# Reordering of the projection, softmax and route-normalisation steps on the Vector and Scalar engines in the attention block

A Trainium2 kernel in raw Bass, reviewed for correctness before it was run.

## The reference

~~~python
import numpy as np
import jax
import jax.numpy as jnp
def _softmax(x, axis=-1):
    return jax.nn.softmax(x, axis=axis)
def _gelu(x):
    return jax.nn.gelu(x, approximate=True)
def _silu(x):
    return jax.nn.silu(x)
def _sigmoid(x):
    return jax.nn.sigmoid(x)
def _layernorm(x, axis=-1, eps=1e-05):
    m = jnp.mean(x, axis=axis, keepdims=True)
    v = jnp.var(x, axis=axis, keepdims=True)
    return (x - m) / jnp.sqrt(v + eps)
def _scatter_add(tgt, idx, src, axis=0):
    return tgt.at[idx].add(src)
def _segment_sum(src, seg, n):
    return jax.ops.segment_sum(src, seg, n)
kernel_name = 'mk_hybrid_d1_jaxref_r8_69a1b1'
def setup_inputs(seed: int=0):
    np.random.seed(seed)
    _w = jnp.asarray
    def _L0_attn_a_setup():
        import jax, jax.numpy as jnp
        import numpy as np
        B, T, D = (4, 256, 128)
        H = 4
        K = D // H
        V = D // H
        M = 64
        GATE_LOGIT_NORMALIZER = 8.0
        NORM_EPS = 1e-05
        def _swish(x):
            return x * jax.nn.sigmoid(x)
        def _gsa_recurrence(q, k, v, s, g, scale):
            b, t, h, dk = q.shape
            dv = v.shape[-1]
            m = s.shape[-1]
            def step(carry, inp):
                hk, hv = carry
                q_t, k_t, v_t, s_t, g_t = inp
                ge = jnp.exp(g_t)
                hk = hk * ge[:, :, None, :] + k_t[..., :, None] * s_t[..., None, :]
                logits = jnp.einsum('bhk,bhkm->bhm', q_t * scale, hk)
                p = jax.nn.softmax(logits, axis=-1)
                hv = hv * ge[..., :, None] + s_t[..., :, None] * v_t[..., None, :]
                o_t = jnp.einsum('bhm,bhmv->bhv', p, hv)
                return ((hk, hv), o_t)
            init = (jnp.zeros((b, h, dk, m), q.dtype), jnp.zeros((b, h, m, dv), q.dtype))
            xs = tuple((jnp.moveaxis(a, 1, 0) for a in (q, k, v, s, g)))
            _, o = jax.lax.scan(step, init, xs)
            return jnp.moveaxis(o, 0, 1)
        key = jax.random.key(seed)
        ks = jax.random.split(key, 6)
        sc = lambda n: 1.0 / np.sqrt(n)
        return {'x': jax.random.normal(ks[0], (B, T, D), jnp.float32), 'Wq': jax.random.normal(ks[1], (D, H * K), jnp.float32) * sc(D), 'Wk': jax.random.normal(ks[2], (D, H * K), jnp.float32) * sc(D), 'Wv': jax.random.normal(ks[3], (D, H * V), jnp.float32) * sc(D), 'Wf': jax.random.normal(ks[4], (D, H * M), jnp.float32) * sc(D), 'g_norm_w': jnp.ones((V,), jnp.float32), 'Wo': jax.random.normal(ks[5], (H * V, D), jnp.float32) * sc(H * V)}
    _L0_attn_a_in = _L0_attn_a_setup()
    def _L0_attn_b_setup():
        import math
        import jax, jax.numpy as jnp
        import numpy as np
        D_MODEL = 128
        D_STATE = 64
        BATCH = 8
        SEQLEN = 256
        def _reference_tuple_inner(x, log_Lam_real, Lam_imag, B_real, B_imag, C_real, C_imag, D, log_dt, W_out, b_out):
            B, L, H = x.shape
            N = log_Lam_real.shape[0]
            dt = jnp.exp(log_dt)
            Lam_r = -jnp.exp(log_Lam_real)
            mag = jnp.exp(Lam_r * dt)
            Lbar_r = mag * jnp.cos(Lam_imag * dt)
            Lbar_i = mag * jnp.sin(Lam_imag * dt)
            Bu_r = jnp.einsum('blh,nh->bln', x, dt * B_real)
            Bu_i = jnp.einsum('blh,nh->bln', x, dt * B_imag)
            def step(carry, bu):
                sr, si = carry
                bur, bui = bu
                nr = Lbar_r * sr - Lbar_i * si + bur
                ni = Lbar_r * si + Lbar_i * sr + bui
                return ((nr, ni), (nr, ni))
            sr0 = jnp.zeros((B, N), dtype=x.dtype)
            si0 = jnp.zeros((B, N), dtype=x.dtype)
            (sr, si), (SR, SI) = jax.lax.scan(step, (sr0, si0), (jnp.swapaxes(Bu_r, 0, 1), jnp.swapaxes(Bu_i, 0, 1)))
            y = jnp.einsum('lbn,hn->blh', SR, C_real) - jnp.einsum('lbn,hn->blh', SI, C_imag) + D * x
            out = y @ W_out.T + b_out
            return (out, (sr, si))
        key = jax.random.key(seed)
        ks = jax.random.split(key, 8)
        x = jax.random.normal(ks[0], (BATCH, SEQLEN, D_MODEL), dtype=jnp.float32)
        log_Lam_real = jnp.log(0.5 * jnp.ones((D_STATE,), dtype=jnp.float32))
        Lam_imag = math.pi * jnp.arange(D_STATE, dtype=jnp.float32)
        B_real = 0.02 * jax.random.normal(ks[1], (D_STATE, D_MODEL), dtype=jnp.float32)
        B_imag = 0.02 * jax.random.normal(ks[2], (D_STATE, D_MODEL), dtype=jnp.float32)
        C_real = 0.02 * jax.random.normal(ks[3], (D_MODEL, D_STATE), dtype=jnp.float32)
        C_imag = 0.02 * jax.random.normal(ks[4], (D_MODEL, D_STATE), dtype=jnp.float32)
        Dp = jnp.ones((D_MODEL,), dtype=jnp.float32)
        log_dt = jnp.zeros((1,), dtype=jnp.float32)
        W_out = 0.02 * jax.random.normal(ks[5], (D_MODEL, D_MODEL), dtype=jnp.float32)
        b_out = jnp.zeros((D_MODEL,), dtype=jnp.float32)
        return {'x': x, 'log_Lam_real': log_Lam_real, 'Lam_imag': Lam_imag, 'B_real': B_real, 'B_imag': B_imag, 'C_real': C_real, 'C_imag': C_imag, 'D': Dp, 'log_dt': log_dt, 'W_out': W_out, 'b_out': b_out}
    _L0_attn_b_in = _L0_attn_b_setup()
    def _L0_ffn_setup():
        import jax, jax.numpy as jnp
        import numpy as np
        D_MODEL = 128
        D_FF = 512
        NUM_EXPERTS = 8
        TOP_K = 2
        BATCH = 4
        SEQ = 256
        key = jax.random.key(seed)
        ks = jax.random.split(key, 8)
        s = 0.02
        x = jax.random.normal(ks[0], (BATCH, SEQ, D_MODEL), dtype=jnp.float32)
        router_w = jax.random.normal(ks[1], (D_MODEL, NUM_EXPERTS), dtype=jnp.float32) * s
        router_b = jnp.zeros((NUM_EXPERTS,), dtype=jnp.float32)
        W1 = jax.random.normal(ks[2], (NUM_EXPERTS, D_MODEL, D_FF), dtype=jnp.float32) * s
        b1 = jnp.zeros((NUM_EXPERTS, D_FF), dtype=jnp.float32)
        W2 = jax.random.normal(ks[3], (NUM_EXPERTS, D_FF, D_MODEL), dtype=jnp.float32) * s
        b2 = jnp.zeros((NUM_EXPERTS, D_MODEL), dtype=jnp.float32)
        return {'x': x, 'router_w': router_w, 'router_b': router_b, 'W1': W1, 'b1': b1, 'W2': W2, 'b2': b2}
    _L0_ffn_in = _L0_ffn_setup()
    _d = {'L0_attn_a_x': _L0_attn_a_in['x'], 'L0_attn_a_Wq': _L0_attn_a_in['Wq'], 'L0_attn_a_Wk': _L0_attn_a_in['Wk'], 'L0_attn_a_Wv': _L0_attn_a_in['Wv'], 'L0_attn_a_Wf': _L0_attn_a_in['Wf'], 'L0_attn_a_g_norm_w': _L0_attn_a_in['g_norm_w'], 'L0_attn_a_Wo': _L0_attn_a_in['Wo'], 'L0_attn_b_log_Lam_real': _L0_attn_b_in['log_Lam_real'], 'L0_attn_b_Lam_imag': _L0_attn_b_in['Lam_imag'], 'L0_attn_b_B_real': _L0_attn_b_in['B_real'], 'L0_attn_b_B_imag': _L0_attn_b_in['B_imag'], 'L0_attn_b_C_real': _L0_attn_b_in['C_real'], 'L0_attn_b_C_imag': _L0_attn_b_in['C_imag'], 'L0_attn_b_D': _L0_attn_b_in['D'], 'L0_attn_b_log_dt': _L0_attn_b_in['log_dt'], 'L0_attn_b_W_out': _L0_attn_b_in['W_out'], 'L0_attn_b_b_out': _L0_attn_b_in['b_out'], 'L0_ffn_router_w': _L0_ffn_in['router_w'], 'L0_ffn_router_b': _L0_ffn_in['router_b'], 'L0_ffn_W1': _L0_ffn_in['W1'], 'L0_ffn_b1': _L0_ffn_in['b1'], 'L0_ffn_W2': _L0_ffn_in['W2'], 'L0_ffn_b2': _L0_ffn_in['b2']}
    _x0 = _d['L0_attn_a_x']
    _d['L0_attn_a_x'] = jax.random.normal(jax.random.fold_in(jax.random.key(seed), 1), (2, 1024, 128), dtype=_x0.dtype)
    del _x0
    return _d
def reference(L0_attn_a_x, L0_attn_a_Wq, L0_attn_a_Wk, L0_attn_a_Wv, L0_attn_a_Wf, L0_attn_a_g_norm_w, L0_attn_a_Wo, L0_attn_b_log_Lam_real, L0_attn_b_Lam_imag, L0_attn_b_B_real, L0_attn_b_B_imag, L0_attn_b_C_real, L0_attn_b_C_imag, L0_attn_b_D, L0_attn_b_log_dt, L0_attn_b_W_out, L0_attn_b_b_out, L0_ffn_router_w, L0_ffn_router_b, L0_ffn_W1, L0_ffn_b1, L0_ffn_W2, L0_ffn_b2):
    def _L0_attn_a_ref(x, Wq, Wk, Wv, Wf, g_norm_w, Wo):
        import jax, jax.numpy as jnp
        import numpy as np
        B, T, D = (4, 256, 128)
        H = 4
        K = D // H
        V = D // H
        M = 64
        GATE_LOGIT_NORMALIZER = 8.0
        NORM_EPS = 1e-05
        def _swish(x):
            return x * jax.nn.sigmoid(x)
        def _gsa_recurrence(q, k, v, s, g, scale):
            b, t, h, dk = q.shape
            dv = v.shape[-1]
            m = s.shape[-1]
            def step(carry, inp):
                hk, hv = carry
                q_t, k_t, v_t, s_t, g_t = inp
                ge = jnp.exp(g_t)
                hk = hk * ge[:, :, None, :] + k_t[..., :, None] * s_t[..., None, :]
                logits = jnp.einsum('bhk,bhkm->bhm', q_t * scale, hk)
                p = jax.nn.softmax(logits, axis=-1)
                hv = hv * ge[..., :, None] + s_t[..., :, None] * v_t[..., None, :]
                o_t = jnp.einsum('bhm,bhmv->bhv', p, hv)
                return ((hk, hv), o_t)
            init = (jnp.zeros((b, h, dk, m), q.dtype), jnp.zeros((b, h, m, dv), q.dtype))
            xs = tuple((jnp.moveaxis(a, 1, 0) for a in (q, k, v, s, g)))
            _, o = jax.lax.scan(step, init, xs)
            return jnp.moveaxis(o, 0, 1)
        b, t, d = x.shape
        q = _swish((x @ Wq).reshape(b, t, H, K))
        k = _swish((x @ Wk).reshape(b, t, H, K))
        v = (x @ Wv).reshape(b, t, H, V)
        f = jax.nn.log_sigmoid((x @ Wf).reshape(b, t, H, M)) / GATE_LOGIT_NORMALIZER
        s = 1.0 - jnp.exp(f)
        o = _gsa_recurrence(q, k, v, s, f, scale=K ** (-0.5))
        o = o * jax.lax.rsqrt(jnp.mean(o * o, axis=-1, keepdims=True) + NORM_EPS) * g_norm_w
        return o.reshape(b, t, H * V) @ Wo
    def _L0_attn_b_ref(x, log_Lam_real, Lam_imag, B_real, B_imag, C_real, C_imag, D, log_dt, W_out, b_out):
        import math
        import jax, jax.numpy as jnp
        import numpy as np
        D_MODEL = 128
        D_STATE = 64
        BATCH = 8
        SEQLEN = 256
        def _reference_tuple_inner(x, log_Lam_real, Lam_imag, B_real, B_imag, C_real, C_imag, D, log_dt, W_out, b_out):
            B, L, H = x.shape
            N = log_Lam_real.shape[0]
            dt = jnp.exp(log_dt)
            Lam_r = -jnp.exp(log_Lam_real)
            mag = jnp.exp(Lam_r * dt)
            Lbar_r = mag * jnp.cos(Lam_imag * dt)
            Lbar_i = mag * jnp.sin(Lam_imag * dt)
            Bu_r = jnp.einsum('blh,nh->bln', x, dt * B_real)
            Bu_i = jnp.einsum('blh,nh->bln', x, dt * B_imag)
            def step(carry, bu):
                sr, si = carry
                bur, bui = bu
                nr = Lbar_r * sr - Lbar_i * si + bur
                ni = Lbar_r * si + Lbar_i * sr + bui
                return ((nr, ni), (nr, ni))
            sr0 = jnp.zeros((B, N), dtype=x.dtype)
            si0 = jnp.zeros((B, N), dtype=x.dtype)
            (sr, si), (SR, SI) = jax.lax.scan(step, (sr0, si0), (jnp.swapaxes(Bu_r, 0, 1), jnp.swapaxes(Bu_i, 0, 1)))
            y = jnp.einsum('lbn,hn->blh', SR, C_real) - jnp.einsum('lbn,hn->blh', SI, C_imag) + D * x
            out = y @ W_out.T + b_out
            return (out, (sr, si))
        return _reference_tuple_inner(x, log_Lam_real, Lam_imag, B_real, B_imag, C_real, C_imag, D, log_dt, W_out, b_out)[0]
    def _L0_ffn_ref(x, router_w, router_b, W1, b1, W2, b2):
        import jax, jax.numpy as jnp
        import numpy as np
        D_MODEL = 128
        D_FF = 512
        NUM_EXPERTS = 8
        TOP_K = 2
        BATCH = 4
        SEQ = 256
        logits = jnp.einsum('bsd,de->bse', x, router_w) + router_b
        topk_scores, topk_idx = jax.lax.top_k(logits, TOP_K)
        topk_gates = jax.nn.softmax(topk_scores, axis=-1)
        onehot = jax.nn.one_hot(topk_idx, NUM_EXPERTS, dtype=x.dtype)
        combine = jnp.einsum('bsk,bske->bse', topk_gates, onehot)
        combine_e = jnp.moveaxis(combine, -1, 0)
        def expert_step(acc, params):
            w1, bb1, w2, bb2, c = params
            h = jax.nn.relu(jnp.einsum('bsd,df->bsf', x, w1) + bb1)
            y = jnp.einsum('bsf,fd->bsd', h, w2) + bb2
            return (acc + y * c[..., None], None)
        out, _ = jax.lax.scan(expert_step, jnp.zeros_like(x), (W1, b1, W2, b2, combine_e))
        return out
    x = L0_attn_a_x
    x = x + _L0_attn_a_ref(_layernorm(x, axis=-1), L0_attn_a_Wq, L0_attn_a_Wk, L0_attn_a_Wv, L0_attn_a_Wf, L0_attn_a_g_norm_w, L0_attn_a_Wo)
    x = x + _L0_ffn_ref(_layernorm(x, axis=-1), L0_ffn_router_w, L0_ffn_router_b, L0_ffn_W1, L0_ffn_b1, L0_ffn_W2, L0_ffn_b2)
    x = x + _L0_attn_b_ref(_layernorm(x, axis=-1), L0_attn_b_log_Lam_real, L0_attn_b_Lam_imag, L0_attn_b_B_real, L0_attn_b_B_imag, L0_attn_b_C_real, L0_attn_b_C_imag, L0_attn_b_D, L0_attn_b_log_dt, L0_attn_b_W_out, L0_attn_b_b_out)
    x = x + _L0_ffn_ref(_layernorm(x, axis=-1), L0_ffn_router_w, L0_ffn_router_b, L0_ffn_W1, L0_ffn_b1, L0_ffn_W2, L0_ffn_b2)
    return x
_drawn_inputs = setup_inputs
def setup_inputs(seed=0):
    import zlib
    import numpy as np
    out = dict(_drawn_inputs(seed))
    spreads = {'L0_attn_a_g_norm_w': (1.0, 0.2),
     'L0_attn_b_log_Lam_real': (-0.6931471824645996, 0.6),
     'L0_attn_b_D': (1.0, 0.599),
     'L0_attn_b_b_out': (0.0, 0.1),
     'L0_ffn_router_b': (0.0, 0.1),
     'L0_ffn_b1': (0.0, 0.281),
     'L0_ffn_b2': (0.0, 0.1)}
    factors = {'L0_attn_a_Wq': 5.49,
     'L0_attn_a_Wk': 5.035,
     'L0_attn_b_Lam_imag': 64.0,
     'L0_attn_b_B_real': 5.828,
     'L0_attn_b_B_imag': 5.936,
     'L0_attn_b_C_real': 5.871,
     'L0_attn_b_C_imag': 5.958}
    for name, (base, spread) in spreads.items():
        noise = np.random.default_rng([zlib.crc32(name.encode()), seed]).standard_normal(out[name].shape)
        drawn = base * np.exp(spread * noise) if base else spread * noise
        out[name] = jnp.asarray(drawn.astype(out[name].dtype))
    for name, factor in factors.items():
        out[name] = (out[name] * factor).astype(out[name].dtype)
    return out
~~~

## The kernel before

This version passed the check below.

Parts that the change does not touch are left out, as marked.

~~~python
from contextlib import ExitStack
import numpy as np
import concourse.bass as bass
from concourse import mybir
F32 = mybir.dt.float32
U32 = mybir.dt.uint32
I32 = mybir.dt.int32
ALU = mybir.AluOpType
ACT = mybir.ActivationFunctionType
AX_X = mybir.AxisListType.X
P = 128
B = 2
T = 1024
D = 128
H = 4
K = D // H
M = 64
C = 64
NCHUNK = T // C
NPAIR = NCHUNK // 2
GATE_NORM = 8.0
EPS = 1e-5
E = 8
FF = 512
FB = FF // P
N = 64
NTILE = B * T * 2 // P + E
GROUP = 4
NGROUP = NTILE // GROUP
REGION = B * T + P
SPARE = E * REGION - (NTILE - E) * P
ROWS = E * REGION + E * P
LN_MAX = float(2 ** 60)
# ... lines 34 to 36 left out
ROUND = 12582912.0
LEVELS = 10
ANGLES_AT = 14
LATE = 4 + 3 + 1 + E + 2 + 2 * E
class Names:
    pass
def constants():
    p = np.arange(P)
    b, t = p // C, p % C
    same = b[:, None] == b[None, :]
    mid = t <= C // 2 - 1
    cols = {
        "ident": np.eye(P),
        "cum": -1 / GATE_NORM * same * ((t[:, None] <= t[None, :]) * 1.0 - mid[:, None] * 1.0),
        "causal": (t[:, None] <= np.arange(C)[None, :]) * 1.0,
        "spans": -1 / GATE_NORM * np.stack([(b == 0) & ~mid, (b == 0) & mid, (b == 1) & ~mid, (b == 1) & mid], 1),
        "earlier": (p[:, None] < p[None, :]) * 1.0,
        "ones": np.ones((P, P)),
        "experts": np.tile(np.arange(E), (P, 1)),
        "base": np.tile(np.arange(E) * REGION, (P, 1)),
        "tiles": np.tile(np.arange(NTILE), (P, 1)),
        "tile_rows": np.tile(np.arange(NTILE) * P, (P, 1)),
        "digits": np.tile(float(E) ** (np.arange(NTILE + GROUP) % GROUP), (P, 1)),
        "powers": np.tile(2.0 ** np.arange(LEVELS), (P, 1)),
        "sign": np.where(p < N, 1.0, -1.0)[:, None],
    }
    at, where = 0, {}
# ... lines 64 to 86 left out
FIRST, LAST = Pair(0, 0, 0), Pair(NPAIR - 1, (NPAIR - 1) // 2, (NPAIR - 1) % 2)
def is_first(pair):
    return isinstance(pair.n, int) and pair.n == 0
def is_last(pair):
    return isinstance(pair.n, int) and pair.n == NPAIR - 1
def semaphores(ctx, nc, prefix, names):
    sems = [nc.alloc_semaphore(name=prefix + n) for n in names.split()]
    ctx.callback(nc.clear_and_free_semaphores, sems)
    return sems
def memory(ctx, nc):
    def sb(name, *free, dt=F32):
        return ctx.enter_context(nc.sbuf_tensor(name, [P, *free], dt))
# ... lines 99 to 103 left out
    m.psum = ctx.enter_context(nc.psum_tensor("banks", [P, 8, 512], F32))
# ... lines 105 to 146 left out
def zero_padded_operands(ctx, nc):
    def sb2(name, *free):
        return [ctx.enter_context(nc.sbuf_tensor(f"{name}{i}", [P, *free], F32)) for i in range(2)]
# ... lines 150 to 152 left out
    z.pt = ctx.enter_context(nc.sbuf_tensor("weights_t", [P, 2, 2, 2, P], F32))
    return z
def setup(nc, m, a, dram, z, loads):
    with ExitStack() as ctx:
# ... lines 157 to 159 left out
        th = ctx.enter_context(nc.sbuf_tensor("su_theta", [P, 2], F32))
        ang = ctx.enter_context(nc.sbuf_tensor("su_angles", [P, LEVELS], F32))
        turns = ctx.enter_context(nc.sbuf_tensor("su_turns", [P, LEVELS], F32))
        half = ctx.enter_context(nc.sbuf_tensor("su_half_sine", [P, LEVELS], F32))
        eL = ctx.enter_context(nc.sbuf_tensor("su_decay_rate", [P, 2], F32))
        stats = ctx.enter_context(nc.sbuf_tensor("su_stats", [P, NCHUNK, 6], F32))
# ... lines 166 to 178 left out
        def _(dve):
# ... lines 180 to 189 left out
            def within_half_turn(x, k):
                own(nc.vector.tensor_scalar(k, x, float(1 / (2 * np.pi)), ROUND, ALU.mult, ALU.add))
                own(nc.vector.tensor_scalar(k, k, -ROUND, None, ALU.add))
                for part in (TWO_PI_1, TWO_PI_2, TWO_PI_3):
                    own(nc.vector.scalar_tensor_tensor(x, k, -part, x, ALU.mult, ALU.add))
            within_half_turn(th[:, 0:1], th[:, 1:2])
            dve.wait_ge(loads.const, 16)
            own(nc.vector.tensor_scalar(ang[:], m.c["powers"], th[:, 0:1], None, ALU.mult))
            within_half_turn(ang[:], turns[:])
            own(nc.vector.tensor_scalar(ang[:], ang[:], 3.1415925, -3.1415925, ALU.min, ALU.max))
            assert count[0] == ANGLES_AT
            dve.wait_ge(loads.x, 16 * B)
# ... lines 202 to 208 left out
            dve.wait_ge(s.moments, 1)
            nc.vector.tensor_scalar(m.rstd[:], m.moments[:, :, 1], EPS, None, ALU.add).then_inc(s.moments, 1)
            dve.wait_ge(loads.attn, 16 * (7 + H))
            own(nc.vector.tensor_scalar(m.w_o[:], m.w_o[:], m.g_norm[:], None, ALU.mult))
            for kind, w in enumerate((m.w_q[:], m.w_zkv[:, 256:384])):
                for e in range(2):
# ... lines 215 to 219 left out
            own(nc.vector.tensor_scalar(m.turn_cos[:], m.turn_cos[:], -2.0, 1.0, ALU.mult, ALU.add))
            own(nc.vector.tensor_scalar(m.mag[:], m.mag[:], eL[:, 1:2], None, ALU.mult))
        @block.scalar
        def _(act):
# ... lines 224 to 255 left out
def rotation_tables(nc, pool, m, s, product, product2):
# ... lines 257 to 264 left out
    for k in range(LEVELS):
        n = 2 ** k
        old, new = slice(0, n), slice(n, 2 * n)
        c, d = m.turn_cos[:, k:k + 1], m.turn_sin[:, k:k + 1]
        v.tensor_scalar(product[:, old], m.sin[:, old], d, None, ALU.mult)
        v.tensor_scalar(product2[:, old], m.cos[:, old], d, None, ALU.mult)
        v.tensor_scalar(m.cos[:, new], m.cos[:, old], c, None, ALU.mult)
        own(v.tensor_scalar(m.sin[:, new], m.sin[:, old], c, None, ALU.mult))
        v.tensor_tensor(m.cos[:, new], m.cos[:, new], product[:, old], ALU.subtract)
        own(v.tensor_tensor(m.sin[:, new], m.sin[:, new], product2[:, old], ALU.add))
    own(v.tensor_scalar(m.sin[:], m.sin[:], m.c["sign"], None, ALU.mult))
def late_setup(nc, m, loads):
    with ExitStack() as ctx:
# ... lines 278 to 284 left out
        def _(dve):
            dve.wait_ge(loads.late, 16 * LATE)
            nc.vector.tensor_scalar(m.b_in[:], m.b_in[:], m.lam[:, 3:4], None, ALU.mult).then_inc(s.dve, 1)
            nc.vector.tensor_copy(m.c_mats[:, 192:256], m.c_mats[:, 0:64])
            nc.vector.tensor_scalar(m.c_mats[:, 128:192], m.c_mats[:, 64:128], -1.0, None, ALU.mult).then_inc(s.dve, 1)
            dve.wait_ge(s.dve, 2)
            nc.vector.tensor_scalar(m.c_mats[:, 64:128], m.c_mats[:, 64:128], -1.0, None, ALU.mult).then_inc(s.dve, 1)
            dve.wait_ge(s.pe, 1)
            nc.vector.tensor_copy(m.b_in_t[:], m.bank[0][:, 0:128])
# ... lines 294 to 296 left out
            dve.wait_ge(s.dve, 4)
            nc.vector.tensor_scalar(m.out_x[:], m.w_out_t[:], m.d_col[:], None, ALU.mult)
            nc.vector.tensor_copy(m.b1[:], m.bank[2][:, 0:E * FB])
            dve.wait_ge(s.pe, 2)
# ... lines 301 to 321 left out
class Route:
    def __init__(self, ctx, nc, m, a, dram, prefix):
        def sb(name, *free, dt=F32):
            return ctx.enter_context(nc.sbuf_tensor(prefix + name, [P, *free], dt))
# ... lines 326 to 374 left out
    def vector_norm(self, dve, n):
# ... lines 376 to 385 left out
        wait(dve, s.mv, (n.n + 1) * 2)
        nc.vector.tensor_scalar(ln.ve[:], ln.mv[:, :, 1], EPS, None, ALU.add).then_inc(s.var_eps, 1)
    def gpsimd_norm(self, pool, n, minus_half):
        wait(pool, self.s.var_eps, n.n + 1)
        wait(pool, self.s.xn, n.n)
        self.nc.gpsimd.tensor_tensor(self.ln.rstd[:], self.ln.ve[:], minus_half[:, 0, 0:2], ALU.pow).then_inc(self.s.rstd, 1)
    def vector_normed(self, dve, n):
        wait(dve, self.s.rstd, n.n + 1)
        wait(dve, self.scattered(n.par), n.half * 64)
# ... lines 395 to 433 left out
    def vector_choose(self, dve, n):
# ... lines 435 to 458 left out
        wait(dve, s.exp_margin, n.n + 1)
        nc.vector.tensor_scalar(self.gate_sum[:], self.e_margin[:], 1.0, None, ALU.add).then_inc(s.gate_sum, 1)
        wait(dve, s.gate_sum, n.n + 1)
        nc.vector.reciprocal(self.gates[:, :, 0], self.gate_sum[:]).then_inc(s.gate1, 1)
# ... lines 463 to 485 left out
    def gpsimd_scatter(self, pool, n):
        wait_apart(pool, self.s.slots, n.n + 1, self.ready)
        for u in range(2):
            for k in range(2):
                self.nc.gpsimd.indirect_dma_start(
                    self.rows_out[:, :], bass.IndirectOffsetOnAxis(ap=self.slots[n.par][:, 2 * u + k:2 * u + k + 1], axis=0),
                    self.xn[n.par][:, u, :], None).then_inc(self.scattered(n.par), 16)
    def gpsimd_wait(self, pool):
        for par in range(2):
            pool.wait_ge(self.scattered(par), 64 * (NPAIR // 2))
    def vector_plan(self, dve):
# ... lines 497 to 504 left out
        own(nc.vector.tensor_scalar(self.tiles[:], self.count[:], 1.0 / P, 0.5 - 0.5 / P, ALU.mult, ALU.add))
        own(nc.vector.tensor_scalar(self.tiles[:], self.tiles[:], ROUND, None, ALU.add))
        own(nc.vector.tensor_scalar(self.tiles[:], self.tiles[:], -ROUND, None, ALU.add))
        own(nc.vector.tensor_tensor_scan(self.tiles_to[:], m.c["ones"][:, 0:E], self.tiles[:], 0.0, ALU.mult, ALU.add))
        by_tile = [P, NTILE, E]
# ... lines 510 to 529 left out
        own(nc.vector.scalar_tensor_tensor(self.digits[:, 0:NTILE], self.owner[:], float(E - 1), m.c["digits"][:, 0:NTILE],
                                           ALU.min, ALU.mult))
        by_group = self.digits[:].rearrange("p (q k) -> p q k", k=GROUP)
        own(nc.vector.tensor_reduce(self.four[:], by_group, AX_X, ALU.add))
# ... lines 534 to 544 left out
def attention_and_route(nc, m, a, dram, z, loads):
    with ExitStack() as ctx:
        def sb(name, *free, dt=F32):
            return ctx.enter_context(nc.sbuf_tensor("at_" + name, [P, *free], dt))
# ... lines 549 to 551 left out
        s.xn, s.x_t_ps, s.x_t = semaphores(ctx, nc, "at_", "xn x_t_ps x_t")
        s.z_ps, s.qk_ps, s.exp_z, s.exp_kqk, s.capped, s.log1, s.soft = \
            semaphores(ctx, nc, "at_", "z_ps qk_ps exp_z exp_kqk capped log1 soft")
        s.ge_ready, s.v_ready, s.sig_sum, s.sig, s.k_ready, s.q_ready, s.kt_ready = \
            semaphores(ctx, nc, "at_", "ge_ready v_ready sig_sum sig k_ready q_ready kt_ready")
        s.g_ps, s.d_ps, s.d_sb, s.decays, s.s_ready, s.a_ps, s.a_sb = \
            semaphores(ctx, nc, "at_", "g_ps d_ps d_sb decays s_ready a_ps a_sb")
# ... lines 559 to 574 left out
        exp_z = sb("exp_z", 2, 256)
        exp_kqk = sb("exp_kqk", 768)
        sig = sb("sigmoid", 768)
        soft = sb("softplus", 2, 256)
# ... lines 579 to 617 left out
        def _(pe):
# ... lines 619 to 744 left out
            def o_transposed(n):
                if not is_last(n):
                    wait(pe, s.soft, n.n + 2)
                    wait(pe, s.k_ready, n.n + 2)
# ... lines 749 to 757 left out
            def body(n):
                state_transposed(n, 0)
                if not is_last(n):
                    x_transposed(n.step(1))
                raw_logits(n, 0)
                state_transposed(n, 1)
                if not is_last(n):
                    project(n.step(1))
                raw_logits(n, 1)
                if not is_last(n):
                    project_transposed(n.step(1))
                weights_transposed(n)
                if not is_last(n):
                    gate_sums(n.step(1))
                weights_by_slots(n)
                outputs_of_states(n, parts[:-1])
                wait(pe, s.sk_sb, n.n * 2 + 2)
                if not is_last(n):
                    span_sums(n.step(1))
                outputs_of_pair(n)
                if not is_first(n):
                    wait(pe, s.d_sb, n.n + 2 if not is_last(n) else NPAIR)
                    r.tensor_transposed(pe, n.step(-1))
                if not is_last(n):
                    attend(n.step(1))
                if not is_first(n):
                    r.tensor_logits(pe, n.step(-1))
                if not is_last(n):
                    slots_transposed(n.step(1))
                o_transposed(n)
                if not is_last(n):
                    updates(n.step(1))
                project_out(n)
                if not is_first(n):
                    r.tensor_ranks(pe, n.step(-1))
            x_transposed(FIRST)
            project(FIRST)
            project_transposed(FIRST)
            gate_sums(FIRST)
            span_sums(FIRST)
            attend(FIRST)
            slots_transposed(FIRST)
            updates(FIRST)
            pe.wait_ge(s.d_sb, 1)
            over_pairs(pe, body)
            r.tensor(pe, LAST)
        @block.vector
        def _(dve):
            def normed(n):
                wait(dve, s.x_t_ps, n.n)
                for u in range(2):
                    c = n.n * 2 + u
                    at = slice(c, c + 1) if isinstance(c, int) else bass.ds(c, 1)
                    ins = nc.vector.tensor_scalar(xn[:, u, :], chunk_rows(m, n, u), m.moments[:, at, 0], m.rstd[:, at],
                                                  ALU.subtract, ALU.mult)
                ins.then_inc(s.xn, 1)
            def projections(n):
                wait(dve, s.exp_z, n.n + 1)
                nc.vector.tensor_scalar(exp_z[:], exp_z[:], LN_MAX, None, ALU.min).then_inc(s.capped, 1)
                wait(dve, s.exp_kqk, n.n + 1)
                nc.vector.tensor_scalar(exp_kqk[:], exp_kqk[:], LN_MAX, None, ALU.min).then_inc(s.sig_sum, 1)
                wait(dve, s.o_ps, n.n - 1)
                for b in range(B):
                    rows = slice(64 * b, 64 * b + 64)
                    ins = nc.vector.tensor_copy(kv[n.par][rows, :, :, 1, b, :],
                                                z_ps[rows, :, 384:512].rearrange("p u (h k) -> p u h k", h=H))
                ins.then_inc(s.v_ready, 1)
            def gated(n):
                wait(dve, s.sig, n.n + 1)
                for b in range(B):
                    rows = slice(64 * b, 64 * b + 64)
                    ins = nc.vector.tensor_tensor(kv[n.par][rows, :, :, 0, b, :],
                                                  z_ps[rows, :, 256:384].rearrange("p u (h k) -> p u h k", h=H),
                                                  sig[rows, 0:256].rearrange("p (u h k) -> p u h k", u=2, h=H), ALU.mult)
                ins.then_inc(s.k_ready, 1)
                wait(dve, s.q_spread, n.n)
                nc.vector.scalar_tensor_tensor(q_raw[:].rearrange("p e u t -> p (e u t)"), qk_ps[:, 0:256],
                                               float(K) ** -0.5, sig[:, 256:512], ALU.mult, ALU.mult).then_inc(s.q_ready, 1)
                nc.vector.tensor_tensor(k_t[n.par][:].rearrange("p e u t -> p (e u t)"), qk_ps[:, 256:512],
                                        sig[:, 512:768], ALU.mult).then_inc(s.kt_ready, 1)
            def softplus(n):
                wait(dve, s.log1, n.n + 1)
                nc.vector.scalar_tensor_tensor(soft[:], z_ps[:, :, 0:256], -1.0, exp_z[:], ALU.mult, ALU.max).then_inc(s.soft, 1)
            def slots(n):
                wait(dve, s.decays, n.n + 1)
                wait(dve, s.r_ps, n.n - 1)
                nc.vector.scalar_tensor_tensor(slot[n.par][:], ge[:], 1.0, e_minus[:], ALU.subtract, ALU.mult,
                                               reverse0=True).then_inc(s.s_ready, 1)
            def causal():
                return m.c["causal"].unsqueeze(1).to_broadcast([P, 2 * H, C])
            def mask_a(n):
                wait(dve, s.a_ps, n.n + 1)
                wait(dve, s.r_ps, n.n)
                nc.vector.tensor_tensor(a_sb[:].rearrange("j u e p t -> j (u e p) t"),
                                        qk_ps.rearrange("p (a t) -> p a t", t=C), causal(), ALU.mult).then_inc(s.a_sb, 1)
            def new_states(n):
                wait(dve, s.d_sb, n.n + 1)
                wait(dve, s.st0, n.n + 1)
                wait(dve, s.u_ps, n.n + 1)
                nc.vector.tensor_tensor(t0[:].rearrange("p c b h k -> p (c b h k)"), st0[:].rearrange("p c b h k -> p (c b h k)"),
                                        g_ps[:, 0:256], ALU.add).then_inc(s.t0, 1)
                nc.vector.tensor_tensor(d01[:], d_sb[n.par][:, 0, :, 0, :], d_sb[n.par][:, 1, :, 1, :],
                                        ALU.mult).then_inc(s.d01, 1)
                wait(dve, s.d01, n.n + 1)
                nc.vector.tensor_tensor(st1[:].rearrange("p c b h k -> p c (b h) k"), t0[:].rearrange("p c b h k -> p c (b h) k"),
                                        d01[:].rearrange("p b h -> p (b h)").unsqueeze(2).unsqueeze(1).to_broadcast([P, 2, 4, K]),
                                        ALU.mult).then_inc(s.st1, 1)
                wait(dve, s.st1, n.n + 1)
                nc.vector.tensor_tensor(t1[:].rearrange("p c b h k -> p (c b h k)"), st1[:].rearrange("p c b h k -> p (c b h k)"),
# ... lines 867 to 886 left out
                                        maxes[:].rearrange("p u h -> p (u h)").unsqueeze(2).to_broadcast([P, 2 * H, M]),
                                        ALU.subtract).then_inc(s.shifted, 1)
            def softmax_out(n):
                wait(dve, s.probs, n.n + 1)
                nc.vector.tensor_tensor(pw[:].rearrange("p u m -> p (u m)"), probs[:].rearrange("p u h m -> p (u h m)"),
                                        e_plus[n.par][:].rearrange("p u m -> p (u m)"), ALU.mult).then_inc(s.pw, 1)
                nc.vector.tensor_reduce(sums[:].rearrange("p u h -> p (u h)"), flat(probs), AX_X, ALU.add).then_inc(s.sums, 1)
            def mask_b(n):
                wait(dve, s.b_ps, n.n + 1)
                nc.vector.tensor_tensor(b_sb[:].rearrange("p u h t -> p (u h) t"),
                                        g_ps.rearrange("p (a t) -> p a t", t=C), causal(), ALU.mult).then_inc(s.b_sb, 1)
            def out_norm_start(n):
                wait(dve, s.sums, n.n + 1)
                nc.vector.tensor_tensor(s2[:], sums[:], sums[:], ALU.mult).then_inc(s.s2, 1)
                wait(dve, s.sq, n.n + 1)
                nc.vector.tensor_reduce(ms[:].rearrange("p u h -> p (u h)"), flat(sq), AX_X, ALU.add).then_inc(s.ms, 1)
                wait(dve, s.ms, n.n + 1)
                nc.vector.scalar_tensor_tensor(ms[:], s2[:], EPS, ms[:], ALU.mult, ALU.add).then_inc(s.oe, 1)
            def out_norm(n):
                wait(dve, s.o_rstd, n.n + 1)
                nc.vector.tensor_tensor(on[:].rearrange("p u (h k) -> p (u h) k", h=H),
                                        e_ps[:, 0:256].rearrange("p (a k) -> p a k", k=K),
                                        o_rstd[:].rearrange("p u h -> p (u h)").unsqueeze(2).to_broadcast([P, 2 * H, K]),
                                        ALU.mult).then_inc(s.on, 1)
            def residual(n):
                wait(dve, s.y_ps, n.n + 1)
                x = m.x[:, bass.ds(n.n * 2 * D, 2 * D)]
                nc.vector.tensor_tensor(x, y_ps[:, 0:256], x, ALU.add).then_inc(s.x1, 1)
            def body(n):
                mask_a(n)
                if not is_last(n):
                    normed(n.step(1))
                if not is_first(n) and not is_first(n.step(-1)):
                    r.vector_choose(dve, n.step(-2))
                if not is_first(n):
                    residual(n.step(-1))
                if not is_first(n) and not is_first(n.step(-1)):
                    r.vector_place(dve, n.step(-2))
                new_states(n)
                if not is_first(n):
                    r.vector_norm(dve, n.step(-1))
                    r.vector_normed(dve, n.step(-1))
                softmax_in(n)
                if not is_last(n):
                    projections(n.step(1))
                softmax_out(n)
                if not is_last(n):
                    softplus(n.step(1))
                    gated(n.step(1))
                mask_b(n)
                if not is_last(n):
                    slots(n.step(1))
                out_norm_start(n)
                if not is_last(n):
                    carry_state(n)
                out_norm(n)
            nc.vector.memset(st0[:], 0.0).then_inc(s.st0, 1)
            nc.vector.memset(r.before[:, 0, :], 0.0)
            nc.vector.memset(minus_half[:], -0.5).then_inc(s.const_ready, 1)
            normed(FIRST)
            projections(FIRST)
            softplus(FIRST)
            gated(FIRST)
            slots(FIRST)
            over_pairs(dve, body)
            r.vector_choose(dve, LAST.step(-1))
            residual(LAST)
            r.vector_place(dve, LAST.step(-1))
            r.vector_norm(dve, LAST)
            r.vector_normed(dve, LAST)
            r.vector_choose(dve, LAST)
            r.vector_place(dve, LAST)
            r.vector_plan(dve)
        @block.scalar
        def _(act):
            def x_transposed(n):
                wait(act, s.x_t_ps, n.n + 1)
                wait(act, s.qk_ps, n.n)
                nc.scalar.copy(x_t[:].rearrange("p u t -> p (u t)"), xt_ps[:, 0:256]).then_inc(s.x_t, 1)
            def exps(n):
                wait(act, s.z_ps, n.n + 1)
                wait(act, s.soft, n.n)
                nc.scalar.activation(exp_z[:], z_ps[:, :, 0:256], ACT.Exp, scale=-1.0).then_inc(s.exp_z, 1)
                wait(act, s.sig, n.n)
                nc.scalar.activation(exp_kqk[:, 0:256].rearrange("p (u d) -> p u d", u=2), z_ps[:, :, 256:384], ACT.Exp,
                                     scale=-1.0)
                wait(act, s.qk_ps, n.n + 1)
                nc.scalar.activation(exp_kqk[:, 256:768], qk_ps, ACT.Exp, scale=-1.0).then_inc(s.exp_kqk, 1)
            def spread_q(n):
                wait(act, s.q_ready, n.n + 1)
                wait(act, s.r_ps, n.n - 1)
                for b in range(B):
                    for p in range(2):
                        rows = slice(64 * b + 32 * p, 64 * b + 32 * p + 32)
                        ins = nc.scalar.copy(q_t[n.par][rows, :, :, p, C * b:C * b + C],
                                             q_raw[rows].rearrange("k e u t -> k u e t"))
                ins.then_inc(s.q_spread, 1)
            def sigmoids(n):
                wait(act, s.sig_sum, n.n + 1)
                wait(act, s.kt_ready, n.n)
                nc.scalar.activation(sig[:], exp_kqk[:], ACT.Ln, bias=1.0).then_inc(s.sig_log, 1)
                wait(act, s.sig_log, n.n + 1)
                nc.scalar.activation(sig[:], sig[:], ACT.Exp, scale=-1.0).then_inc(s.sig, 1)
# ... lines 990 to 1002 left out
                nc.scalar.activation(d_sb[n.par][:].rearrange("s u b k p -> s (u b k p)"), h_ps[:, 0:16],
                                     ACT.Exp).then_inc(s.d_sb, 1)
            def state_transposed(n, u):
                wait(act, s.sk_ps, n.n * 2 + u + 1)
                wait(act, s.r_ps, n.n)
                nc.scalar.copy(sk_sb[u][:], h_ps[:, 0:P]).then_inc(s.sk_sb, 1)
            def slots_transposed(n):
                wait(act, s.st_ps, n.n + 1)
                wait(act, s.b_ps, n.n)
                nc.scalar.copy(st_sb[:].rearrange("p u h t -> p (u h t)"), f_ps).then_inc(s.st_sb, 1)
            def probabilities(n):
                wait(act, s.shifted, n.n + 1)
                wait(act, s.pw, n.n)
                nc.scalar.activation(probs[:], logits[:], ACT.Exp).then_inc(s.probs, 1)
            def weights_transposed(n):
                wait(act, s.pt_ps, n.n + 1)
                wait(act, s.o_ps, n.n)
                for e in range(2):
                    rows = slice(64 * e, 64 * e + 64)
                    ins = nc.scalar.copy(pt_sb[rows, :, :, e, :], f_ps[rows, :].rearrange("s (u p t) -> s u p t", u=2, p=2))
                ins.then_inc(s.pt_sb, 1)
            def squares(n):
                wait(act, s.o_ps, n.n + 1)
                wait(act, s.ms, n.n)
                nc.scalar.activation(sq[:].rearrange("p u h k -> p (u h k)"), e_ps[:, 0:256], ACT.Square,
                                     scale=float(K) ** -0.5).then_inc(s.sq, 1)
            def o_transposed(n):
                wait(act, s.ot_ps, n.n + 1)
                wait(act, s.y_ps, n.n)
                nc.scalar.copy(ot_sb[:].rearrange("p u t -> p (u t)"), ot_ps[:, 0:256]).then_inc(s.ot_sb, 1)
            def output_rstd(n):
                wait(act, s.oe, n.n + 1)
                wait(act, s.on, n.n)
                nc.scalar.activation(o_rstd[:], ms[:], ACT.Ln).then_inc(s.o_log, 1)
                wait(act, s.o_log, n.n + 1)
                nc.scalar.activation(o_rstd[:], o_rstd[:], ACT.Exp, scale=-0.5).then_inc(s.o_rstd, 1)
            def body(n):
                state_transposed(n, 0)
                if not is_last(n):
                    x_transposed(n.step(1))
                state_transposed(n, 1)
                probabilities(n)
                if not is_last(n):
                    exps(n.step(1))
                    log1(n.step(1))
                    sigmoids(n.step(1))
                weights_transposed(n)
                if not is_last(n):
                    decays(n.step(1))
                    spread_q(n.step(1))
                squares(n)
                output_rstd(n)
                if not is_first(n):
                    r.scalar_transposed(act, n.step(-1))
                if not is_last(n):
                    slots_transposed(n.step(1))
                o_transposed(n)
                if not is_first(n):
                    r.scalar_margin(act, n.step(-1))
            nc.scalar.preload_act_table_set("natural_log_exp_and_others")
            x_transposed(FIRST)
            exps(FIRST)
            log1(FIRST)
            sigmoids(FIRST)
            spread_q(FIRST)
            decays(FIRST)
            slots_transposed(FIRST)
            over_pairs(act, body)
            r.scalar(act, LAST)
        @block.gpsimd
        def _(pool):
            def body(n):
                if not is_first(n):
                    r.gpsimd_norm(pool, n.step(-1), minus_half)
                    r.gpsimd_scatter(pool, n.step(-1))
            rotation_tables(nc, pool, m, s, table_product, table_product2)
            pool.wait_ge(s.const_ready, 1)
            over_pairs(pool, body)
            r.gpsimd_norm(pool, LAST, minus_half)
            r.gpsimd_scatter(pool, LAST)
            r.gpsimd_wait(pool)
        @block.sync
        def _(sp):
            for i, side in enumerate(("real", "imag")):
                half_ = slice(N * i, N * i + N)
                sp.dma_start(m.b_in[half_, :], a["L0_attn_b_B_" + side]).then_inc(loads.late, 16)
                sp.dma_start(m.c_mats[:, half_], a["L0_attn_b_C_" + side]).then_inc(loads.late, 16)
# ... lines 1090 to 1103 left out
_INS = """L0_attn_a_x L0_attn_a_Wq L0_attn_a_Wk L0_attn_a_Wv L0_attn_a_Wf L0_attn_a_g_norm_w L0_attn_a_Wo
# ... lines 1105 to 1107 left out
def experts(nc, m, rows_in, rows_out, prefix):
    with ExitStack() as ctx:
        def sb(name, *free, dt=F32):
            return ctx.enter_context(nc.sbuf_tensor(prefix + name, [P, *free], dt))
# ... lines 1112 to 1123 left out
        LASTQ = NGROUP - 1
# ... lines 1125 to 1248 left out
class Gather:
    def __init__(self, ctx, nc, m, rows, ready, prefix):
        def sb(name, *free, dt=F32):
            return ctx.enter_context(nc.sbuf_tensor(prefix + name, [P, *free], dt))
# ... lines 1253 to 1270 left out
    def gpsimd(self, pool, n):
# ... lines 1272 to 1274 left out
        for j in range(4):
            self.nc.gpsimd.indirect_dma_start(
                self.y[n.par][:, j, :], None, self.rows[:, :],
                bass.IndirectOffsetOnAxis(ap=self.index[n.par][:, j:j + 1], axis=0)).then_inc(self.arrived(n.par), 16)
    def vector_sum(self, dve, n, out):
# ... lines 1280 to 1290 left out
def space_and_route(nc, m, a, dram):
    with ExitStack() as ctx:
        def sb(name, *free, dt=F32):
            return ctx.enter_context(nc.sbuf_tensor("sp_" + name, [P, *free], dt))
# ... lines 1295 to 1318 left out
        def _(pe):
            def body(n):
# ... lines 1321 to 1328 left out
                pe.matmul(in_ps[:, 256:512], m.b_in_swap[:], x_all, start=True, stop=True).then_inc(s.in_ps, 1)
                if not is_first(n):
                    r.tensor(pe, n.step(-1))
                wait(pe, s.back_sin, n.n + 1)
# ... lines 1333 to 1343 left out
        def _(dve):
# ... lines 1345 to 1347 left out
            def start(n):
# ... lines 1349 to 1359 left out
                wait(dve, s.mv, n.n + 1)
                nc.vector.tensor_scalar(ln.ve[:], ln.mv[:, :, 1], EPS, None, ALU.add).then_inc(s.var_eps, 1)
                wait(dve, s.rstd, n.n + 1)
                for u in range(2):
# ... lines 1364 to 1366 left out
            def recur(n):
# ... lines 1368 to 1378 left out
                for b in range(B):
                    before = 0.0 if is_first(n) else state[1 - n.par][:, b, 2 * C - 1:2 * C]
                    ins = nc.vector.tensor_tensor_scan(state[n.par][:, b, :], m.mag[:], turned[:, b, :], before,
                                                       ALU.mult, ALU.add)
# ... lines 1383 to 1392 left out
            def body(n):
                if not is_last(n):
                    g.vector_index(dve, n.step(1))
                start(n)
                if not is_first(n):
                    r.vector_norm(dve, n.step(-1))
                    r.vector_normed(dve, n.step(-1))
                recur(n)
                if not is_first(n):
                    r.vector_choose(dve, n.step(-1))
                    r.vector_place(dve, n.step(-1))
# ... lines 1404 to 1407 left out
            nc.vector.memset(minus_half[:], -0.5).then_inc(s.const_ready, 1)
            g.vector_index(dve, FIRST)
            over_pairs(dve, body)
            r.vector_norm(dve, LAST)
            r.vector_normed(dve, LAST)
            r.vector_choose(dve, LAST)
            r.vector_place(dve, LAST)
            r.vector_plan(dve)
        @block.scalar
        def _(act):
            def body(n):
                wait(act, s.x_t_ps, n.n + 1)
                wait(act, s.out_ps, n.n - 1)
                nc.scalar.copy(x_t[n.par][:].rearrange("p u t -> p (u t)"), t_ps[:, 0:256]).then_inc(s.x_t, 1)
                if not is_first(n):
                    r.scalar(act, n.step(-1))
            over_pairs(act, body)
            r.scalar(act, LAST)
        @block.gpsimd
        def _(pool):
            def body(n):
                if not is_last(n):
                    g.gpsimd(pool, n.step(1))
                wait(pool, s.var_eps, n.n + 1)
                wait(pool, s.xn, n.n)
                nc.gpsimd.tensor_tensor(ln.rstd[:], ln.ve[:], minus_half[:, 0, 0:2], ALU.pow).then_inc(s.rstd, 1)
                if not is_first(n):
                    r.gpsimd_norm(pool, n.step(-1), minus_half)
                    r.gpsimd_scatter(pool, n.step(-1))
            pool.wait_ge(s.const_ready, 1)
            g.gpsimd(pool, FIRST)
            over_pairs(pool, body)
            r.gpsimd_norm(pool, LAST, minus_half)
# ... lines 1441 to 1446 left out
def gather_and_store(nc, m, rows, out):
    with ExitStack() as ctx:
# ... lines 1449 to 1453 left out
        x4 = [ctx.enter_context(nc.sbuf_tensor(f"go_x4_{i}", [P, 2, D], F32)) for i in range(2)]
        block = ctx.enter_context(nc.Block())
        @block.vector
        def _(dve):
            def body(n):
                if not is_last(n):
                    g.vector_index(dve, n.step(1))
                wait(dve, stored[n.par], n.half * 32)
                g.vector_sum(dve, n, x4[n.par][:].rearrange("p u d -> p (u d)"))
            nc.vector.memset(g.both[:], 0.0).then_inc(s.const_ready, 1)
            dve.wait_ge(s.const_ready, 1)
            g.vector_index(dve, FIRST)
            over_pairs(dve, body)
        @block.gpsimd
        def _(pool):
            def body(n):
                if not is_last(n):
                    g.gpsimd(pool, n.step(1))
            pool.wait_ge(s.const_ready, 1)
            g.gpsimd(pool, FIRST)
            over_pairs(pool, body)
            pool.wait_ge(g.s.carried, NPAIR)
# ... lines 1476 to 1485 left out
def program(nc, a, out):
    with ExitStack() as ctx:
        m = memory(ctx, nc)
        def rows(name, count):
            return [nc.dram_tensor(f"{name}{i}", (count, D), F32, kind="Internal").ap() for i in range(2)]
# ... lines 1491 to 1509 left out
def kernel(**inputs):
# ... lines 1511 to 1514 left out
    for name in [*_INS, "constants"]:
        x = constants()[0] if name == "constants" else np.ascontiguousarray(inputs[name])
        arrays[f"in_{name}_dram"] = x
        args[name] = nc.dram_tensor(f"in_{name}_dram", x.shape, mybir.dt.from_np(x.dtype), kind="ExternalInput").ap()
    out = nc.dram_tensor("out_dram", (B, T, D), F32, kind="ExternalOutput").ap()
# ... lines 1520 to 1523 left out
~~~

## The change

The change shortens the chain between the projections of the next pair and the softmax of the current one. `projections` is split into `gates_and_values` (cap of `exp_z`, copy of the values) and `cap_sigmoids` (cap of `exp_kqk`), so that the first part runs before `softmax_in`. On the Scalar engine `exps` and `log1` of the next pair move ahead of `probabilities`, filling the time in which that engine waited for the shifted logits. The route's `vector_normed` moves behind `gated`, off the path to the softmax.

~~~diff
--- before.py
+++ after.py
@@ -810,19 +810,20 @@
                     at = slice(c, c + 1) if isinstance(c, int) else bass.ds(c, 1)
                     ins = nc.vector.tensor_scalar(xn[:, u, :], chunk_rows(m, n, u), m.moments[:, at, 0], m.rstd[:, at],
                                                   ALU.subtract, ALU.mult)
                 ins.then_inc(s.xn, 1)
-            def projections(n):
+            def gates_and_values(n):
                 wait(dve, s.exp_z, n.n + 1)
                 nc.vector.tensor_scalar(exp_z[:], exp_z[:], LN_MAX, None, ALU.min).then_inc(s.capped, 1)
-                wait(dve, s.exp_kqk, n.n + 1)
-                nc.vector.tensor_scalar(exp_kqk[:], exp_kqk[:], LN_MAX, None, ALU.min).then_inc(s.sig_sum, 1)
                 wait(dve, s.o_ps, n.n - 1)
                 for b in range(B):
                     rows = slice(64 * b, 64 * b + 64)
                     ins = nc.vector.tensor_copy(kv[n.par][rows, :, :, 1, b, :],
                                                 z_ps[rows, :, 384:512].rearrange("p u (h k) -> p u h k", h=H))
                 ins.then_inc(s.v_ready, 1)
+            def cap_sigmoids(n):
+                wait(dve, s.exp_kqk, n.n + 1)
+                nc.vector.tensor_scalar(exp_kqk[:], exp_kqk[:], LN_MAX, None, ALU.min).then_inc(s.sig_sum, 1)
             def gated(n):
                 wait(dve, s.sig, n.n + 1)
                 for b in range(B):
                     rows = slice(64 * b, 64 * b + 64)
@@ -924,16 +925,19 @@
                     r.vector_place(dve, n.step(-2))
                 new_states(n)
                 if not is_first(n):
                     r.vector_norm(dve, n.step(-1))
-                    r.vector_normed(dve, n.step(-1))
+                if not is_last(n):
+                    gates_and_values(n.step(1))
                 softmax_in(n)
                 if not is_last(n):
-                    projections(n.step(1))
+                    cap_sigmoids(n.step(1))
                 softmax_out(n)
                 if not is_last(n):
                     softplus(n.step(1))
                     gated(n.step(1))
+                if not is_first(n):
+                    r.vector_normed(dve, n.step(-1))
                 mask_b(n)
                 if not is_last(n):
                     slots(n.step(1))
                 out_norm_start(n)
@@ -943,9 +947,10 @@
             nc.vector.memset(st0[:], 0.0).then_inc(s.st0, 1)
             nc.vector.memset(r.before[:, 0, :], 0.0)
             nc.vector.memset(minus_half[:], -0.5).then_inc(s.const_ready, 1)
             normed(FIRST)
-            projections(FIRST)
+            gates_and_values(FIRST)
+            cap_sigmoids(FIRST)
             softplus(FIRST)
             gated(FIRST)
             slots(FIRST)
             over_pairs(dve, body)
@@ -1040,12 +1045,13 @@
                 state_transposed(n, 0)
                 if not is_last(n):
                     x_transposed(n.step(1))
                 state_transposed(n, 1)
-                probabilities(n)
                 if not is_last(n):
                     exps(n.step(1))
                     log1(n.step(1))
+                probabilities(n)
+                if not is_last(n):
                     sigmoids(n.step(1))
                 weights_transposed(n)
                 if not is_last(n):
                     decays(n.step(1))
~~~

## The check

The check is the build for the chip, then a run in the instruction-level simulator with its race detector on. The run must end, and the outputs must be finite and agree with the reference within bounds. The ways it can end:

A. it passes
B. a data race: two accesses to the same memory (SBUF, PSUM or DRAM) that nothing orders, a PSUM bank conflict among them
C. a semaphore race: a wait that different increments can meet, or an increment or clear that is not ordered with a wait and can change what the wait sees
D. deadlock or hang: instructions wait on each other for ever, whether the build finds the cycle, the simulator stops, or the run times out
E. NaN or inf turns up in an output or on the way
F. wrong values: finite, but they differ from the reference by more than the check allows
G. a read of memory that was never written or still holds another tile's data, or an access out of bounds
H. the build refuses the kernel: no space, an operand or instruction that the hardware rules do not allow, or a check of the builder such as low-precision accumulation
I. the chip stops the program with an error

## The review, before the run

Only program order changes. No semaphore, buffer, shape or formula is new, so the risk lies in orders that the old sequence gave for free.

**Deadlock, trip n**
- `gates_and_values(n+1)` waits for `exp_z` >= n+2. That needs the first activation of `exps(n+1)`, then `project(n+1)`, `x_transposed(n+1)` and `normed(n+1)`. All come earlier on their engines.
- In the tensor body `project(n+1)` precedes `raw_logits(n, 1)`, which `softmax_in(n)` consumes. So it cannot depend on `softmax_in(n)` or anything later.
- `exps(n+1)` also waits for `qk_ps` >= n+2 from `project_transposed(n+1)`. That call follows `raw_logits(n, 1)` and nothing visible ties it to `probs(n)`.
- `log1(n+1)` needs `capped`, now issued before `softmax_in`. `probabilities(n)` needs `shifted`, which follows. `cap_sigmoids` needs `exp_kqk`, which precedes `probabilities`. No cycle.
- `vector_normed(n-1)` now precedes `mask_b(n)`, which the pair outputs presumably need. It waits for `rstd` (pool, after `vector_norm(n-1)` and the scatter of n-2, whose `vector_place` is earlier in this trip) and for the scatter of n-3. No cycle.
- `r.tensor_transposed(n-1)` stands after `outputs_of_pair(n)`, so the later `xn` only delays it.

**Counts.** `capped`, `sig_sum`, `v_ready`, `exp_z` and `exp_kqk` still rise once per pair. FIRST runs both halves. At LAST both halves, `exps`, `log1` and `sigmoids` are skipped, while `probabilities` stays unconditional.

**SBUF reuse**
- `exp_z` is rewritten after `wait(act, s.soft, n.n)`, so `softplus` of the previous pair has read it.
- `exp_kqk` is rewritten after `wait(act, s.sig, n.n)`.
- `kv[n.par]` is guarded by `wait(dve, s.o_ps, n.n - 1)`; for pair n+1 this means the outputs of n-1 are done.
- `probs` is rewritten after `shifted(n)`, which follows the `sums` reduction of the previous pair on the Vector engine.
- `ln.mv` and `ln.ve` are not rewritten until `vector_norm` of the next trip.

**PSUM, `z_ps`: the least trusted place**
- `z_ps` spans two banks, one per u, each with 512 fp32 columns.
- `exps` reads it twice: columns 0:256 for `exp_z`, then `z_ps[:, :, 256:384]` into `exp_kqk[:, 0:256]`. Only the first activation increments `exp_z`. The second is covered by `exp_kqk`.
- Formerly the Vector engine waited for `exp_kqk` before `nc.vector.tensor_copy(kv[n.par][rows, :, :, 1, b, :], z_ps[rows, :, 384:512]...)`. The copy therefore came after every Scalar read of those banks.
- Now that wait sits in `cap_sigmoids`. Before the copy there remain `exp_z` and an old `o_ps` value. Nothing orders the copy against the second activation.
- The columns are disjoint (256:384 against 384:512), but banks and partitions are the same. The Trainium skill's page "PSUM — Partial Sum Buffer" says a Scalar read against a Vector read of one bank and quadrant collides, disjoint columns included.
- By the skill's Vector and Scalar cycle formulas, the cap takes about (58 + 512/2)/0.96 = 327 ns. The second activation takes about (172 + 256)/1.2 = 357 ns and needs no new semaphore to start. The windows meet or nearly meet, and no semaphore separates them.
- The pattern occurs at FIRST and in every trip but the last.

**Other banks**
- `softplus` reads `z_ps` after `log1`, behind all of `exps`.
- `gated` reads `z_ps` and `qk_ps` after `sig`.
- `o_transposed` on the tensor engine waits for `soft` and `k_ready`, both later than the value copy on the in-order Vector engine.
- `softmax_in` now overlaps `exps`. The raw logits cannot share `z_ps` or `qk_ps`, since both are rewritten for n+1 around `raw_logits(n, 1)`.

**Numerics and build.** Same operations, operands and caps; nothing new to refuse and no unwritten read.

The doubt is whether the detector counts two reads of one bank as a conflict. If it wants a write, this version passes.

A 0.38, B 0.53, C 0.01, D 0.04, E 0.01, F 0.01, G 0.01, H 0.005, I 0.005

Forecast: B

## The result

The version failed with a data race.

~~~text
PsumBankConflict: PSUM bank conflict (core 0): DVE READ(banks) and the earlier Activation READ(banks) both use PSUM bank 1, partitions 0-31, and nothing orders them: the earlier instruction is Activation instruction #19 and engine DVE is only synchronized with Activation instructions through #18. Two engines may not access one 2048-byte PSUM bank within the same 32-partition quadrant at the same time, reads included and whether or not their bytes overlap (here partitions 0-127 on Activation and 0-63 on DVE): the bank is one single-ported RAM per partition and the hardware does not arbitrate. On trn2 the NEFF runs to completion and NRT reports TRAINIUM_NC_ERROR_TYPE_PSUM_COLLISION (NRT_EXEC_COMPLETED_WITH_ERR, code 1004), a colliding read can return corrupted data and a colliding Activation or DVE write is mostly dropped; measured for every pairing of a PE write, an Activation read or write and a DVE read or write in one block, clean across quadrants and across banks. Order the two with a semaphore wait, or put them on different banks. (neuron-cc's scheduler fences such pairs, in a pass concourse does not run; Tile serializes the accesses to each PSUM bank.)
Prior Instruction I-2060 : ACT Activation out=[dt.float32@at_exp_kqk_set:[[768, 128], [1, 256]]] in=[dt.float32@banks_set+768:[[4096, 128], [512, 2], [1, 128]], 0, -1, 0] func=ActivationFunctionType.Exp 
Current Instruction I-1193 : DVE TensorCopy out=[dt.float32@kv0_set+64:[[1024, 64], [128, 8], [1, 32]]] in=[dt.float32@banks_set+896:[[4096, 64], [512, 2], [1, 128]]] 
~~~

## The repair

A later version passed the same check. Against the failing version:

~~~diff
--- before.py
+++ after.py
@@ -964,23 +964,23 @@
             r.vector_plan(dve)
         @block.scalar
         def _(act):
             def x_transposed(n):
                 wait(act, s.x_t_ps, n.n + 1)
                 wait(act, s.qk_ps, n.n)
                 nc.scalar.copy(x_t[:].rearrange("p u t -> p (u t)"), xt_ps[:, 0:256]).then_inc(s.x_t, 1)
             def exps(n):
                 wait(act, s.z_ps, n.n + 1)
-                wait(act, s.soft, n.n)
-                nc.scalar.activation(exp_z[:], z_ps[:, :, 0:256], ACT.Exp, scale=-1.0).then_inc(s.exp_z, 1)
                 wait(act, s.sig, n.n)
                 nc.scalar.activation(exp_kqk[:, 0:256].rearrange("p (u d) -> p u d", u=2), z_ps[:, :, 256:384], ACT.Exp,
                                      scale=-1.0)
+                wait(act, s.soft, n.n)
+                nc.scalar.activation(exp_z[:], z_ps[:, :, 0:256], ACT.Exp, scale=-1.0).then_inc(s.exp_z, 1)
                 wait(act, s.qk_ps, n.n + 1)
                 nc.scalar.activation(exp_kqk[:, 256:768], qk_ps, ACT.Exp, scale=-1.0).then_inc(s.exp_kqk, 1)
             def spread_q(n):
                 wait(act, s.q_ready, n.n + 1)
                 wait(act, s.r_ps, n.n - 1)
                 for b in range(B):
                     for p in range(2):
                         rows = slice(64 * b + 32 * p, 64 * b + 32 * p + 32)
                         ins = nc.scalar.copy(q_t[n.par][rows, :, :, p, C * b:C * b + C],
~~~

## Which parts matter

Each of these was run through the same check:

- only the part of the repair at lines 973 to 974 (from `wait(act, s.soft, n.n)`) of the failing version: deadlocked ("DeadlockException: Deadlock detected! / simulate(): machine quiescent with 30 timeline(s) still parked — deadlock: /   core 0 I-1192: parked on SemWait { wait: SyncWait { sync_type: semaphore, id: 110, ant_name: Some("at_exp_z"), wait_mode: sem_ge_imm, wait_value: Some(1), wait_reg: None }, receive_overhead_ns: 7 }")
- only the part of the repair at lines 978 to 978 (from `wait(act, s.qk_ps, n.n + 1)`) of the failing version: failed with a data race ("RaceCondition: Single-core race (core 0) / WRITE(at_exp_z) without proper synchronization with prior op WRITE(at_exp_z) which is Activation instruction #18, but this WRITE is only synchronized with Activation instructions through #17. / Prior Instruction I-2059 : ACT Activation wait:S[at_z_ps]>=1 out=[dt.float32@at_exp_z_set:[[512, 128], [1, 512]]] in=[dt.float32@banks_set+512:[[4096, 128], [512, 2], [1, 256]], 0, -1, 0] func=ActivationFunctionType.Exp  update:S[at_exp_z]++1")

## Why

**The fault.** `z_ps` is read by two engines. On the Scalar engine, `exps` reads it twice: columns 0:256 into `exp_z`, with `.then_inc(s.exp_z, 1)`, and then `z_ps[:, :, 256:384]` into `exp_kqk[:, 0:256]`, with no increment of its own. Only the third activation, on `qk_ps`, increments `exp_kqk`.

On the Vector engine, the value copy reads `z_ps[rows, :, 384:512]`. The old `projections` waited for `exp_kqk` before that copy, so the copy came after all of `exps`. The change moved `wait(dve, s.exp_kqk, n.n + 1)` into `cap_sigmoids`, which follows the copy. What remains in front of the copy is `wait(dve, s.exp_z, n.n + 1)` and `wait(dve, s.o_ps, n.n - 1)`, and neither covers the second activation.

**The message.**
- The earlier access starts at `banks_set+768`. That is 512 + 256: bank 1, column 256, on 128 partitions, with output `at_exp_kqk_set`. It is the second activation, #19.
- The copy starts at `banks_set+896`. That is 512 + 384: bank 1, column 384, on 64 partitions, with output `kv0_set`. It is the half with b = 0.
- Both step by 512 twice, so both read banks 1 and 2.
- The Vector engine is synchronized through #18. The run of line 978 alone, which leaves the code up to there as it was, names #18 as the write of `at_exp_z`.
- The columns are disjoint, but bank and partitions 0-31 are shared, and that is what the checker tests.

The output `kv0` fits the call `gates_and_values(FIRST)`. The run of lines 973 to 974 supports this: it parks I-1192, the number just before the copy's I-1193, on `at_exp_z` at value 1, which is n.n + 1 for FIRST.

**The repair.** It moves the `exp_z` activation, together with its `wait(act, s.soft, n.n)`, behind the activation on columns 256:384. Now the increment of `exp_z` comes from the later of the two Scalar reads of `z_ps`. The Vector engine's existing wait then covers both. This is a real ordering, not a silenced check, and it holds for every pair. The activation on `qk_ps` and its wait still come afterwards, so the value copy need not wait for them.

**The parts.** The two hunks are one move, and neither works alone.
- Lines 973 to 974 alone delete the activation that increments `exp_z`. In code order, the wait for `exp_z` opens `gates_and_values`, and the increment it needs stood first in `exps`. With that gone, the wait at value 1 is never met, and the run deadlocks.
- Line 978 alone leaves the old activation in place and adds a second one. `exps` then writes `exp_z` twice per pair, and the run fails on two unordered writes of `at_exp_z`, the prior one being #18. The later instruction is not printed; it is probably the added activation, since a Vector write behind `exp_z` >= 1 should be ordered after #18.

The moves of `probabilities` and `vector_normed`, and the earlier place of `gates_and_values` in `body`, have nothing to do with the fault. The repair leaves them all as they are, and that version passes.

**Not settled.** Whether the `s.soft` wait could have stayed first while only the activation moved was not run. A wait for `exp_kqk` put back before the copy would restore the old order at the cost of the earlier copy; that was not run either.

## On a chip

It can do harm on a chip. The skill page "PSUM — Partial Sum Buffer" gives a measured `PSUM_COLLISION` with status 1004, and readers that mostly get wrong data, when a Scalar read and a Vector read overlap in one bank and quadrant, disjoint columns included. Whether the two reads overlap in time in this kernel is not shown, since no chip run is given.

## The review in hindsight

The review was right, and the deciding step was asking which of the two Scalar reads of `z_ps` the `exp_z` increment covers: "Only the first activation increments `exp_z`. The second is covered by `exp_kqk`." It then listed the waits left before the copy and named the exact pair that the tool reported, with FIRST among the places where it occurs.

There is one flaw, in the weight given to A. The review ended on "whether the detector counts two reads of one bank as a conflict", although it had just cited the skill page saying that a Scalar read against a Vector read collides. The check names a PSUM bank conflict among its races, and the page states the hazard without needing a write. The nanosecond comparison ("The windows meet or nearly meet") was not needed for the forecast: the message argues from order alone, "synchronized with Activation instructions through #18".

## What to carry to other kernels

When a wait is moved past an instruction, list everything it ordered, not only the buffer it is named after. Here the wait for `exp_kqk` also kept two engines' reads of one PSUM bank apart. Compare PSUM accesses by bank and 32-partition quadrant, read against read included, even where the columns are disjoint. When one engine reads a bank several times, check that the semaphore that releases another engine onto that bank is not incremented by a read before the last of them. Here reordering the two reads put the increment on the last one, and that version passed the check.
